# A change to a kernel

A Trainium2 kernel in raw Bass. Each change is traced through the code before it is run; then its result is given, and at the end why.

## The inputs

From the reference program:

~~~python
kernel_name = 'mk_seq_preln_d1_jaxref_r8_a20de1'
~~~

The reference program's inputs, by name, type and shape:

~~~text
L0_attn_x: float32 [8, 512, 128]
L0_attn_Wq: float32 [128, 128]
L0_attn_bq: float32 [128]
L0_attn_Wk: float32 [128, 128]
L0_attn_bk: float32 [128]
L0_attn_Wv: float32 [128, 128]
L0_attn_bv: float32 [128]
L0_attn_Wo: float32 [128, 128]
L0_attn_bo: float32 [128]
L0_ffn_Wqkv: float32 [6, 128, 3072]
L0_ffn_q_scale: float32 [6, 64]
L0_ffn_k_scale: float32 [6, 64]
L0_ffn_Wo: float32 [6, 1024, 128]
L0_ffn_ln_g: float32 [6, 128]
L0_ffn_ln_b: float32 [6, 128]
L0_ffn_W1: float32 [6, 128, 682]
L0_ffn_b1: float32 [6, 682]
L0_ffn_W2: float32 [6, 341, 128]
L0_ffn_b2: float32 [6, 128]
~~~

## The kernel

This version passes the check below. Parts that the changes do not touch are left out, as marked.

~~~python
from contextlib import ExitStack
import numpy as np
import concourse.bass as bass
from concourse import mybir
F32 = mybir.dt.float32
BF16 = mybir.dt.bfloat16
ACT = mybir.ActivationFunctionType
ALU = mybir.AluOpType
AX = mybir.AxisListType.X
P = 128
NSEQ, SEQ, DIM = 8, 512, 128
TOK = NSEQ * SEQ
HEADS = 16
EPS = 1e-5
HD1, PADH = 8, 32
GROUPS = HEADS * PADH // P
HPG = P // PADH
QB = SEQ // P
UNITS = GROUPS * QB * HPG
SETS = UNITS // HPG
UNIT_LIST = [(g, b, i) for g in range(GROUPS) for b in range(QB) for i in range(HPG)]
TR_LAG, PV_LAG = 4, 6
N_PROBS = 8
WO_AT, RES_LN_AT, X_LN_AT, Q_AT, K_AT, V_AT, DIAG_AT = 8, 11, 17, 24, 27, 30, 42
V_STEP = 3
DEPTH, HD, WIN = 6, 64, 32
INNER = HEADS * HD
PAIRS = HEADS // 2
HALF_HD = HD // 2
QHEADS = P // HALF_HD
QUADS = HEADS // QHEADS
TOKS = SEQ // 2
STEPS = 2 * QUADS
BLK = 2 * WIN
KEYS = BLK + WIN
NBLK = SEQ // BLK
NB = TOKS // BLK
QK_SCALE = 8.0
DIM_INNER = int(DIM * 4 * 2 / 3)
CHUNKS = [(c, min(P, DIM_INNER - c)) for c in range(0, DIM_INNER, P)]
NC = len(CHUNKS)
MASKED = 1e30
def wait(eng, sem, value):
    if not (isinstance(value, int) and value <= 0):
        eng.wait_ge(sem, value)
def build_stage1(nc, d, res_sb, u_sb):
    with ExitStack() as st:
        def sb(name, shape, dt=F32):
            return st.enter_context(nc.sbuf_tensor(name, shape, dt))
        def sem(name):
            return st.enter_context(nc.semaphore(name))
        bank = [st.enter_context(nc.psum_tensor(f"s1_bank{i}", [P, 512], F32)) for i in range(8)]
# ... lines 53 to 83 left out
        names = ("loaded const_ready mask_ready ln_mean ln_xc ln_sq ln_var ln_log ln_rstd ln_xn proj_done q_ready k_ready "
                 "v_ready diag_done score_done max_done exp_done rden_done probs_done tr_done pt_vector pt_scalar "
                 "pv_done y_ready wo_done res_done").split()
        S = {n: sem("s1_" + n) for n in names}
# ... lines 88 to 93 left out
        def seq_of(t, s):
            return t[:, bass.ds(s * SEQ, SEQ)]
        def sequences(eng, prepare, unit, finish):
            def units(s, par, first=False, last=False):
                for t in range(UNITS):
                    unit(s, par, t, first, last)
# ... lines 100 to 108 left out
        def behind(s, par, t, lag, first):
            u = t - lag
            if u >= UNITS or (u < 0 and first):
                return None
            return (s, par, u) if u >= 0 else (s - 1, 1 - par, UNITS + u)
        def on_vector(u):
            return u % HPG == 0
        def pt(u):
            return S["pt_vector"] if on_vector(u) else S["pt_scalar"]
        def pt_count(s, u):
            if on_vector(u):
                return s * SETS + (u // HPG + 1)
            return s * (SETS * (HPG - 1)) + (u // HPG * (HPG - 1) + u % HPG)
        @block.sync
        def _(sp):
            for dst, src in loads:
                sp.dma_start(dst, src).then_inc(S["loaded"], 16)
        @block.gpsimd
        def _(pool):
            pool.memset(mean_w[:, :], 1.0 / DIM).then_inc(S["const_ready"], 1)
            pool.memset(eps[:, :], EPS).then_inc(S["const_ready"], 1)
            def normalise(s, u):
                n = P * (UNIT_LIST[u][1] + 1)
                pool.wait_ge(S["rden_done"], s * UNITS + (u + 1))
                row = probs[:, u % N_PROBS, 0:n]
                nc.gpsimd.tensor_tensor(row, row, rden[:, u:u + 1].to_broadcast([P, n]), ALU.mult)\
                  .then_inc(S["probs_done"], 1)
            with pool.Fori(0, NSEQ) as s:
                for u in range(UNITS):
                    normalise(s, u)
        def copy_out(eng_wait, copy, s, u, first):
            nb, of_set = UNIT_LIST[u][1] + 1, u // HPG
            eng_wait(S["tr_done"], s * UNITS + (u + 1))
            if not (first and of_set < 2):
                eng_wait(S["pv_done"], s * SETS + (of_set - 1))
            return copy(probs_t[:, of_set % 2, u % HPG, 0:nb, :].rearrange("p b q -> p (b q)"),
                        tr_bank[u % 2][:, 0:nb * P])
# ... lines 146 to 148 left out
            def square(k):
                act.wait_ge(S["ln_xc"], k + 1)
                nc.scalar.activation(sq[:, :], xc[:, :], ACT.Square).then_inc(S["ln_sq"], 1)
            def inverse_std(k):
                act.wait_ge(S["ln_var"], k + 1)
                nc.scalar.activation(rstd[:, :], proj_bank[:, :], ACT.Ln, bias=eps[:, 0:1]).then_inc(S["ln_log"], 1)
                act.wait_ge(S["ln_log"], k + 1)
                nc.scalar.activation(rstd[:, :], rstd[:, :], ACT.Exp, scale=-0.5).then_inc(S["ln_rstd"], 1)
            def keys(s, par):
                act.wait_ge(S["proj_done"], s * (2 + QB) + 2)
                nc.scalar.activation(k_t[:, par, :], proj_bank[:, :], ACT.Identity, bias=bk[:, 0:1])\
                  .then_inc(S["k_ready"], 1)
            def prepare(s, par, k):
                act.wait_ge(S["loaded"], n_loaded)
                act.preload_act_table_set("natural_log_exp_and_others")
                square(k)
                inverse_std(k)
                keys(s, par)
            def finish(s, k):
                square(k)
                inverse_std(k)
# ... lines 170 to 204 left out
        def _(dve):
# ... lines 206 to 208 left out
            def centre(k, src):
                wait(dve, S["ln_xn"], k)
                dve.wait_ge(S["ln_mean"], k + 1)
                nc.vector.tensor_tensor(xc[:, :], src, proj_bank[:, :], ALU.subtract).then_inc(S["ln_xc"], 1)
            def divide(k, dst):
                dve.wait_ge(S["ln_rstd"], k + 1)
                nc.vector.tensor_tensor(dst, xc[:, :], rstd[:, :], ALU.mult).then_inc(S["ln_xn"], 1)
            def queries(s):
                dve.wait_ge(S["proj_done"], s * (2 + QB) + 1)
                nc.vector.tensor_scalar(q_t[:, :], proj_bank[:, :], bq[:, 0:1], -float(HD1) ** -0.5, ALU.add, ALU.mult)\
                  .then_inc(S["q_ready"], 1)
            def values(s, par, b):
                dve.wait_ge(S["proj_done"], s * (2 + QB) + (2 + b + 1))
                nc.vector.tensor_tensor(v[:, par, b, :], proj_bank[:, :], bv[:, :], ALU.add).then_inc(S["v_ready"], 1)
            def diag(s, par, h):
                dve.wait_ge(S["q_ready"], s + 1)
                nc.vector.tensor_scalar(q_diag[:, par, h, :], q_t[:, :], own_rows[:, h:h + 1], None, ALU.mult)\
                  .then_inc(S["diag_done"], 1)
            def residual(s):
                dve.wait_ge(S["wo_done"], s + 1)
                nc.vector.scalar_tensor_tensor(seq_of(res_sb, s), proj_bank[:, :], bo[:, 0:1], seq_of(x_sb, s),
                                               ALU.add, ALU.add).then_inc(S["res_done"], 1)
            def prepare(s, par, k):
                centre(k, seq_of(x_sb, s))
                divide(k, xn[:, :])
                queries(s)
                for b in range(QB):
                    values(s, par, b)
                for h in range(HEADS):
                    diag(s, par, h)
            def finish(s, k):
                residual(s)
                dve.wait_ge(S["res_done"], s + 1)
                centre(k, seq_of(res_sb, s))
                divide(k, seq_of(u_sb, s))
# ... lines 244 to 278 left out
        def _(pe):
# ... lines 280 to 282 left out
            def mean(src):
                nc.tensor.matmul(proj_bank[:, :], mean_w[:, :], src, start=True, stop=True).then_inc(S["ln_mean"], 1)
            def var(k):
                pe.wait_ge(S["ln_sq"], k + 1)
                nc.tensor.matmul(proj_bank[:, :], mean_w[:, :], sq[:, :], start=True, stop=True).then_inc(S["ln_var"], 1)
            def project(w, ready, count):
                pe.wait_ge(ready, count)
                nc.tensor.matmul(proj_bank[:, :], w[:, :], xn[:, :], start=True, stop=True).then_inc(S["proj_done"], 1)
            def values(s, b):
                if b == 0:
                    pe.wait_ge(S["k_ready"], s + 1)
                else:
                    pe.wait_ge(S["v_ready"], s * QB + b)
                nc.tensor.matmul(proj_bank[:, :], xn[:, b * P:(b + 1) * P], wv[:, :], start=True, stop=True)\
                  .then_inc(S["proj_done"], 1)
            def output(s):
                pe.wait_ge(S["y_ready"], s * GROUPS + GROUPS)
                for g in range(GROUPS):
                    last = nc.tensor.matmul(proj_bank[:, :], wo[:, g, :], y_t[:, g, :],
                                            start=(g == 0), stop=(g == GROUPS - 1))
                last.then_inc(S["wo_done"], 1)
            def prepare(s, par, k):
                mean(seq_of(x_sb, s))
                var(k)
                project(wq, S["ln_xn"], k + 1)
                project(wk, S["q_ready"], s + 1)
                for b in range(QB):
                    values(s, b)
            def finish(s, k):
                output(s)
                pe.wait_ge(S["res_done"], s + 1)
                mean(seq_of(res_sb, s))
                var(k)
                pe.wait_ge(S["ln_xn"], k + 1)
            def unit(s, par, t, first, last):
# ... lines 318 to 330 left out
                if of:
                    us, _, u = of
                    pe.wait_ge(S["probs_done"], us * UNITS + (u + 1))
                    if u >= 2:
                        pe.wait_ge(pt(u - 2), pt_count(us, u - 2))
# ... lines 336 to 368 left out
                if t < UNITS and not last:
                    if t == X_LN_AT:
                        if first:
                            pe.wait_ge(S["v_ready"], QB)
                        else:
                            pe.wait_ge(S["ln_log"], 2 * s + 1)
                        mean(seq_of(x_sb, s + 1))
# ... lines 376 to 381 left out
                    if t >= V_AT and (t - V_AT) % V_STEP == 0 and (t - V_AT) // V_STEP < QB:
                        values(s + 1, (t - V_AT) // V_STEP)
            sequences(pe, prepare, unit, finish)
V_UNITS = [(half, j) for half in range(2) for j in range(NBLK)]
V_PER_STEP = len(V_UNITS) // STEPS
LAG_MIX, LAG_NORM, LAG_SCORE, LAG_VALUE = 1, 2, 3, 4
WO_STEP = LAG_VALUE
LN_STEP = WO_STEP + 1
POOL_Q = [(head, head // 2) for head in range(1, QHEADS)]
VECTOR_Q = [(0, 0)] + [(head, 1 - head // 2) for head in range(QHEADS)]
LN_SCALE = 2.0 ** 16
NORM_FLOOR = 1e-24
def build_stage2(nc, d, res_sb, u_sb, out, depth):
    with ExitStack() as st:
        def sb(name, shape, dt=F32):
            return st.enter_context(nc.sbuf_tensor(name, shape, dt))
        def sem(name):
            return st.enter_context(nc.semaphore(name))
        proj_ps = st.enter_context(nc.psum_tensor("s2_proj", [P, 2, 2, TOKS], F32))
        bank = [st.enter_context(nc.psum_tensor(f"s2_bank{i}", [P, 512], F32)) for i in range(2, 8)]
        ss_bank, score_bank, v_bank, y_bank = bank[0], bank[1:3], bank[3:5], bank[5]
        up_bank = [tuple(proj_ps[:, i, :, :].rearrange("p a t -> p (a t)") for i in range(2)),
                   (score_bank[0][:, :], score_bank[1][:, :]), (v_bank[0][:, :], v_bank[1][:, :])]
        wqk = sb("s2_wqk", [P, QUADS, 4, P])
        wv = sb("s2_wv", [P, INNER])
        wo = sb("s2_wo", [P, PAIRS, DIM])
        qk_scale = sb("s2_qk_scale", [P, 4])
        w1 = sb("s2_w1", [P, 2 * DIM_INNER])
        w2 = sb("s2_w2", [P, NC, DIM])
        vec = sb("s2_vec", [P, 2 + 2 * NC + 1])
        ln_g, ln_b, b2 = vec[:, 0:1], vec[:, 1:2], vec[:, 2 + 2 * NC:3 + 2 * NC]
        rot_cos = sb("s2_cos", [P, 2, 2, SEQ])
        rot_sin = sb("s2_sin", [P, 2, 2, SEQ])
        ident = sb("s2_ident", [P, P])
        ident_b = sb("s2_ident_b", [P, P], BF16)
        band_b = sb("s2_band_b", [P, 2, NB * KEYS], BF16)
        same_head = sb("s2_same_head", [P, P])
        mean_w = sb("s2_mean_w", [P, P])
        eps = sb("s2_eps", [P, 1])
        ln_shift = sb("s2_ln_shift", [P, 1])
        xs = sb("s2_xs", [P, WIN + SEQ])
        v = sb("s2_v", [P, 2, NBLK, INNER // 2])
        sq = sb("s2_sq", [P, 2, 2, 2, TOKS])
        by_sin = sb("s2_by_sin", [P, 2, 2, TOKS])
        rotated = sb("s2_rotated", [P, 2, 2, 2, TOKS])
        inv_norm = sb("s2_inv_norm", [P, 2, 2, TOKS])
        q_diag = sb("s2_q_diag", [P, 2, 2, NB, 2, BLK])
        k_t = sb("s2_k", [P, 2, 2, WIN + SEQ])
        neg_max = sb("s2_neg_max", [P, 2, 2, NB])
        den = sb("s2_den", [P, 2, 2, NB])
        rden = sb("s2_rden", [P, 2, 2, NB])
        probs = sb("s2_probs", [P, 2, 2, NB, KEYS])
        probs_t = sb("s2_probs_t", [P, 2, NB, 2, BLK])
        y_t = sb("s2_y", [P, PAIRS, SEQ])
        xf = sb("s2_xf", [P, SEQ])
        xc = sb("s2_xc", [P, SEQ])
        rstd = sb("s2_rstd", [P, SEQ])
        xa = sb("s2_xa", [P, TOK])
        v_flat = v[:, :, :, :].rearrange("p a b n -> p (a b n)")
        gate = [v_flat[:, c * SEQ:(c + 1) * SEQ] for c in range(NC)]
        hid = [[v_flat[:, c * SEQ:(c + 1) * SEQ] for c in range((par + 1) * NC, (par + 2) * NC)] for par in range(2)]
        names = ("const_in consts cast zeroed attn_w ffn_w tables xs_in proj_done sq_done sqadd_done prod_done "
                 "add_done ss_done guard_done log_done inv_done norm_done qd_done score_done max_done exp_done "
                 "rden_done probs_done tr_done pt_done v_mm v_done pv_done y_done wo_done attn_res "
                 "xf_in f_mean f_xc f_sq f_var f_log f_rstd f_xn f_xa f_up f_gate f_hid f_down ffn_res "
                 "sum_done stored").split()
        S = {n: sem("s2_" + n) for n in names}
        N_ATTN_DMA, N_FFN_DMA = 6, 3
        NQP = len(POOL_Q)
        block = st.enter_context(nc.Block())
        def seq_of(t, s):
            return t[:, bass.ds(s * SEQ, SEQ)]
        def steps(eng, l, body):
            for p in range(STEPS):
                body(l, 0, p, True)
            with eng.Fori(1, NSEQ) as s:
                for p in range(STEPS):
                    body(l, s, p, False)
            for p in range(WO_STEP + 1):
                body(l, NSEQ, p, False)
        def live(s, p, lag, first):
            if first:
                return p >= lag
            return p < lag if isinstance(s, int) else True
        def step_no(l, s, p):
            return l * (NSEQ * STEPS) + s * STEPS + p
        def place(p, lag):
            m = (p - lag) % STEPS
            return m // 2, m % 2, m % 2
        @block.sync
        def _(sp):
            sp.dma_start(ident[:, :], d["c_ident"]).then_inc(S["const_in"], 16)
            sp.dma_start(by_sin[:, :, :, :].rearrange("p a b t -> p (a b t)")[:, 0:2 * NB * KEYS], d["c_band"])\
              .then_inc(S["const_in"], 16)
            sp.dma_start(same_head[:, :], d["c_same_head"]).then_inc(S["const_in"], 16)
            sp.wait_ge(S["zeroed"], 3)
            def layer(l, first):
                def of_layer(name):
                    a = d[name]
                    return (a[0:1] if first else a[bass.ds(l, 1)]).rearrange("o p n -> (o p) n")
                if not first:
                    sp.wait_ge(S["attn_res"], l * NSEQ)
                for dst, src in ((wqk[:, :, :, :].rearrange("p a b n -> p (a b n)"), of_layer("f_wqk")),
                                 (wv[:, :], of_layer("f_wv")),
                                 (wo[:, :, :].rearrange("p a n -> p (a n)"), of_layer("f_wo")),
                                 (qk_scale[:, :], of_layer("f_qk_scale")),
                                 (rot_cos[:, :, 0, :], d["c_cos"]), (rot_sin[:, :, 0, :], d["c_sin"])):
                    sp.dma_start(dst, src).then_inc(S["attn_w"], 16)
                def shifted(s):
                    at = s * SEQ if isinstance(s, int) else sp.snap(s * SEQ)
                    if not isinstance(s, int):
                        sp.wait_ge(S["proj_done"], step_no(l, s, 0))
                    sp.dma_start(xs[0:64, WIN:WIN + SEQ], u_sb[0:64, bass.ds(at, SEQ)]).then_inc(S["xs_in"], 16)
                    sp.dma_start(xs[64:128, WIN + 1:WIN + SEQ], u_sb[64:128, bass.ds(at, SEQ - 1)])\
                      .then_inc(S["xs_in"], 16)
                def shifted_ffn(s):
                    at = s * SEQ if isinstance(s, int) else sp.snap(s * SEQ)
                    sp.wait_ge(S["attn_res"], l * NSEQ + s + 1)
                    sp.dma_start(xf[0:64, :], u_sb[0:64, bass.ds(at, SEQ)]).then_inc(S["xf_in"], 16)
                    sp.dma_start(xf[64:128, 1:SEQ], u_sb[64:128, bass.ds(at, SEQ - 1)]).then_inc(S["xf_in"], 16)
                if not first:
                    sp.wait_ge(S["ffn_res"], (l - 1) * NSEQ + 1)
                shifted(0)
                if not first:
                    sp.wait_ge(S["ffn_res"], l * NSEQ)
                for dst, src in ((w1[:, :], of_layer("f_w1")),
                                 (w2[:, :, :].rearrange("p a n -> p (a n)"), of_layer("f_w2")),
                                 (vec[:, :], of_layer("f_vec"))):
                    sp.dma_start(dst, src).then_inc(S["ffn_w"], 16)
                with sp.Fori(1, NSEQ) as s:
                    shifted(s)
                    shifted_ffn(s - 1)
                shifted_ffn(NSEQ - 1)
            layer(0, True)
            if depth > 1:
                with sp.Fori(1, depth) as l:
                    layer(l, False)
            sp.wait_ge(S["sum_done"], 1)
            sp.dma_start(out, res_sb[:, :]).then_inc(S["stored"], 16)
            sp.wait_ge(S["stored"], 16)
        def write_q(eng, p, head, half):
            par = place(p, LAG_NORM)[2]
            src = slice(HALF_HD * head, HALF_HD * (head + 1))
            row = HD * half + HALF_HD * (head % 2)
            return eng.tensor_tensor(
                q_diag[row:row + HALF_HD, par, head // 2, :, head % 2, :],
                rotated[src, par, 0, half, :].rearrange("p (b q) -> p b q", q=BLK),
                inv_norm[src, par, 0, :].rearrange("p (b q) -> p b q", q=BLK), ALU.mult)
        def write_k(eng, p, pair, half):
            quad, toks, par = place(p, LAG_NORM)
            src, dst = slice(HD * pair, HD * (pair + 1)), slice(HD * half, HD * (half + 1))
            at = WIN + toks * TOKS
            return eng.tensor_tensor(k_t[dst, quad % 2, pair, at:at + TOKS], rotated[src, par, 1, half, :],
                                     inv_norm[src, par, 1, :], ALU.mult)
        @block.gpsimd
        def _(pool):
            pool.memset(xs[:, 0:WIN + 1], 0.0).then_inc(S["zeroed"], 1)
            pool.memset(xf[:, 0:1], 0.0).then_inc(S["zeroed"], 1)
            pool.memset(k_t[:, :, :, 0:WIN], 0.0).then_inc(S["zeroed"], 1)
            pool.memset(q_diag[:, :, :, :, :, :].rearrange("p a b c h q -> p (a b c h q)"), 0.0).then_inc(S["consts"], 1)
            pool.memset(mean_w[:, :], 1.0 / DIM).then_inc(S["consts"], 1)
            pool.memset(eps[:, :], EPS).then_inc(S["consts"], 1)
            pool.memset(ln_shift[:, :], 0.5 * float(np.log(LN_SCALE))).then_inc(S["consts"], 1)
            pool.wait_ge(S["consts"], 4)
            def step(l, s, p, first):
                n = step_no(l, s, p)
                def rotate(half):
                    par = place(p, LAG_MIX)[2]
                    nc.gpsimd.tensor_tensor(rotated[:, par, :, half, :], rotated[:, par, :, half, :],
                                            by_sin[:, :, 1 - half, :], (ALU.subtract, ALU.add)[half])\
                      .then_inc(S["add_done"], 1)
                def normalise(h, written):
                    m, par = n - LAG_SCORE, place(p, LAG_SCORE)[2]
                    if written is not None:
                        pool.wait_ge(S["qd_done"], written)
                    pool.wait_ge(S["rden_done"], 2 * m + (h + 1))
                    part = probs[:, par, h, :, :]
                    by = rden[:, par, h, :].unsqueeze(2).to_broadcast([P, NB, KEYS])
                    nc.gpsimd.tensor_tensor(part, part, by, ALU.mult).then_inc(S["probs_done"], 1)
                norm, score = live(s, p, LAG_NORM, first), live(s, p, LAG_SCORE, first)
                def write(i, before, count):
                    m = n - LAG_NORM
                    if before:
                        pool.wait_ge(S[before], count)
                    write_q(nc.gpsimd, p, *POOL_Q[i]).then_inc(S["qd_done"], 1)
                if live(s, p, LAG_MIX, first):
                    m, par = n - LAG_MIX, place(p, LAG_MIX)[2]
                    if not (first and p <= LAG_NORM):
                        pool.wait_ge(S["qd_done"], NQP * (m - 1))
                    pool.wait_ge(S["sq_done"], m + 1)
                    nc.gpsimd.tensor_tensor(sq[:, par, :, 0, :], sq[:, par, :, 0, :], sq[:, par, :, 1, :], ALU.add)\
                      .then_inc(S["sqadd_done"], 1)
                    pool.wait_ge(S["prod_done"], 2 * m + 2)
                    rotate(0)
                    rotate(1)
                if norm:
                    m = n - LAG_NORM
                    pool.wait_ge(S["inv_done"], m + 1)
                    if not (first and p < LAG_NORM + 2):
                        pool.wait_ge(S["score_done"], 2 * m - 2)
                    write(0, "add_done", 2 * (m + (2 if live(s, p, LAG_MIX, first) else 1)))
                if score:
                    normalise(0, NQP * (n - LAG_NORM) + 1 if norm else NQP * step_no(l, s, 0))
                if norm:
                    write(1, *(("probs_done", 2 * (n - LAG_SCORE) + 1) if score else ("qd_done", NQP * m + 1)))
                if score:
                    normalise(1, NQP * (n - LAG_NORM) + 2 if norm else None)
                if norm:
                    write(2, *(("probs_done", 2 * (n - LAG_SCORE) + 2) if score else ("qd_done", NQP * m + 2)))
            with pool.Fori(0, depth) as l:
                pool.wait_ge(S["attn_w"], l * (16 * N_ATTN_DMA) + 16 * N_ATTN_DMA)
                for half in (1, 0):
                    for i in range(2):
                        by = qk_scale[:, 2 * i + half:2 * i + half + 1].to_broadcast([P, SEQ])
                        for t in (rot_cos, rot_sin):
                            nc.gpsimd.tensor_tensor(t[:, i, half, :], t[:, i, 0, :], by, ALU.mult)\
                              .then_inc(S["tables"], 1)
                    if half:
                        pool.wait_ge(S["tables"], l * 8 + 4)
                steps(pool, l, step)
        @block.scalar
        def _(act):
            act.wait_ge(S["consts"], 4)
            def v_unit(l, s, p, i):
                q = p * V_PER_STEP + i
                half, j = V_UNITS[q]
                act.wait_ge(S["v_mm"], (l * NSEQ + s) * len(V_UNITS) + (q + 1))
                nc.scalar.activation(v[0:KEYS, half, j, :], v_bank[i][0:KEYS, :], ACT.Copy).then_inc(S["v_done"], 1)
            def centred_square(f):
                act.wait_ge(S["f_xc"], f + 1)
                nc.scalar.activation(rstd[:, :], xc[:, :], ACT.Square).then_inc(S["f_sq"], 1)
            def inverse_std(f):
                act.wait_ge(S["f_var"], f + 1)
                nc.scalar.activation(rstd[:, :], ss_bank[:, :], ACT.Ln, bias=eps[:, 0:1]).then_inc(S["f_log"], 1)
                act.wait_ge(S["f_log"], f + 1)
                nc.scalar.activation(rstd[:, :], rstd[:, :], ACT.Exp, scale=-0.5).then_inc(S["f_rstd"], 1)
            def step(l, s, p, first):
                n = step_no(l, s, p)
                full = live(s, p, 0, first)
                if p == 0:
                    act.preload_act_table_set("natural_log_exp_and_others")
                f = l * NSEQ + s - 1
                ln = full and not first
                if live(s, p, LAG_VALUE, first):
                    m = n - LAG_VALUE
                    if not (first and p == LAG_VALUE):
                        act.wait_ge(S["pv_done"], m)
                    for h in range(2):
                        act.wait_ge(S["tr_done"], 2 * m + (h + 1))
                        nc.scalar.activation(
                            probs_t[0:KEYS, h, :, :, :].rearrange("p b h q -> p (b h q)"),
                            score_bank[h][0:KEYS, :], ACT.Copy).then_inc(S["pt_done"], 1)
                if full:
                    v_unit(l, s, p, 0)
                if ln and p == LN_STEP + 1:
                    centred_square(f)
                if ln and p == LN_STEP + 2:
                    inverse_std(f)
                if live(s, p, LAG_SCORE, first):
                    m, par = n - LAG_SCORE, place(p, LAG_SCORE)[2]
                    if not (first and p < LAG_SCORE + 2):
                        act.wait_ge(S["tr_done"], 2 * m - 2)
                    for h in range(2):
                        act.wait_ge(S["max_done"], 2 * m + (h + 1))
                        for b in range(NB):
                            last = nc.scalar.activation(probs[:, par, h, b, :],
                                                        score_bank[h][:, b * KEYS:(b + 1) * KEYS], ACT.Exp,
                                                        scale=-1.0, bias=neg_max[:, par, h, b:b + 1],
                                                        accum_out=den[:, par, h, b:b + 1])
                        last.then_inc(S["exp_done"], 1)
                if full:
                    v_unit(l, s, p, 1)
                if live(s, p, LAG_MIX, first):
                    m, par = n - LAG_MIX, place(p, LAG_MIX)[2]
                    act.wait_ge(S["guard_done"], m + 1)
                    nc.scalar.activation(inv_norm[:, par, :, :], inv_norm[:, par, :, :], ACT.Ln, scale=LN_SCALE)\
                      .then_inc(S["log_done"], 1)
                    act.wait_ge(S["log_done"], m + 1)
                    nc.scalar.activation(inv_norm[:, par, :, :], inv_norm[:, par, :, :], ACT.Exp, scale=-0.5,
                                         bias=ln_shift[:, 0:1]).then_inc(S["inv_done"], 1)
                if full:
                    act.wait_ge(S["proj_done"], n + 1)
                    if not (first and p < 2):
                        act.wait_ge(S["ss_done"], n - 1)
                    nc.scalar.activation(sq[:, place(p, 0)[2], :, :, :], proj_ps[:, :, :, :], ACT.Square)\
                      .then_inc(S["sq_done"], 1)
                if live(s, p, LAG_VALUE, first):
                    m = n - LAG_VALUE
                    quad, half, _ = place(p, LAG_VALUE)
                    act.wait_ge(S["pv_done"], m + 1)
                    if p == LAG_VALUE and not first:
                        act.wait_ge(S["wo_done"], l * NSEQ + s)
                    nc.scalar.activation(y_t[:, 2 * quad:2 * quad + 2, half * TOKS:(half + 1) * TOKS],
                                         y_bank[:, :].rearrange("p (a t) -> p a t", a=2), ACT.Copy)\
                      .then_inc(S["y_done"], 1)
            def ffn_gate(f):
                for c, (_, m) in enumerate(CHUNKS):
                    act.wait_ge(S["f_up"], f * NC + (c + 1))
                    nc.scalar.activation(gate[c][0:m, :], up_bank[c][1][0:m, :], ACT.Gelu,
                                         bias=vec[0:m, 2 + NC + c:3 + NC + c]).then_inc(S["f_gate"], 1)
            with act.Fori(0, depth) as l:
                steps(act, l, step)
                f = l * NSEQ + NSEQ - 1
                centred_square(f)
                inverse_std(f)
                act.wait_ge(S["ffn_w"], l * (16 * N_FFN_DMA) + 16 * N_FFN_DMA)
                with act.Fori(0, NSEQ) as s:
                    ffn_gate(l * NSEQ + s)
        @block.vector
        def _(dve):
            dve.wait_ge(S["const_in"], 48)
            nc.vector.tensor_copy(ident_b[:, :], ident[:, :]).then_inc(S["cast"], 1)
            nc.vector.tensor_copy(band_b[:, :, :].rearrange("p a k -> p (a k)"),
                                  by_sin[:, :, :, :].rearrange("p a b t -> p (a b t)")[:, 0:2 * NB * KEYS])\
              .then_inc(S["cast"], 1)
            dve.wait_ge(S["consts"], 4)
            dve.wait_ge(S["cast"], 2)
            def centre(f):
                dve.wait_ge(S["f_mean"], f + 1)
                nc.vector.tensor_tensor(xc[:, :], xf[:, :], ss_bank[:, :], ALU.subtract).then_inc(S["f_xc"], 1)
            def divide(l, s):
                f = l * NSEQ + s
                dve.wait_ge(S["f_rstd"], f + 1)
                nc.vector.tensor_tensor(xc[:, :], xc[:, :], rstd[:, :], ALU.mult).then_inc(S["f_xn"], 1)
                dve.wait_ge(S["ffn_w"], l * (16 * N_FFN_DMA) + 16 * N_FFN_DMA)
                dve.wait_ge(S["f_xn"], f + 1)
                nc.vector.tensor_scalar(seq_of(xa, s), xc[:, :], ln_g, ln_b, ALU.mult, ALU.add).then_inc(S["f_xa"], 1)
            def step(l, s, p, first):
                n = step_no(l, s, p)
                ln = live(s, p, 0, first) and not first
                if ln and p == LN_STEP + 1:
                    centre(l * NSEQ + s - 1)
                norm, score = live(s, p, LAG_NORM, first), live(s, p, LAG_SCORE, first)
                def least(h):
                    m, par = n - LAG_SCORE, place(p, LAG_SCORE)[2]
                    dve.wait_ge(S["score_done"], 2 * m + (h + 1))
                    nc.vector.tensor_reduce(neg_max[:, par, h, :],
                                            score_bank[h][:, 0:NB * KEYS].rearrange("p (b k) -> p b k", k=KEYS),
                                            AX, ALU.min).then_inc(S["max_done"], 1)
                def inverse_sum(h):
                    m, par = n - LAG_SCORE, place(p, LAG_SCORE)[2]
                    dve.wait_ge(S["exp_done"], 2 * m + (h + 1))
                    nc.vector.reciprocal(rden[:, par, h, :], den[:, par, h, :]).then_inc(S["rden_done"], 1)
                if score:
                    least(0)
                if norm:
                    m = n - LAG_NORM
                    dve.wait_ge(S["inv_done"], m + 1)
                    dve.wait_ge(S["add_done"], 2 * m + 2)
                    if not (first and p < LAG_NORM + 2):
                        dve.wait_ge(S["score_done"], 2 * m - 2)
                    for c in range(2):
                        write_k(nc.vector, p, 0, c)
                if score:
                    least(1)
                if norm:
                    for c in range(2):
                        write_k(nc.vector, p, 1, c)
                if score:
                    inverse_sum(0)
                if norm:
                    for head, c in VECTOR_Q[:2]:
                        write_q(nc.vector, p, head, c)
                if live(s, p, LAG_MIX, first):
                    m, par = n - LAG_MIX, place(p, LAG_MIX)[2]
                    dve.wait_ge(S["ss_done"], m + 1)
                    if not (first and p < LAG_MIX + 2):
                        dve.wait_ge(S["norm_done"], m - 1)
                        dve.wait_ge(S["qd_done"], NQP * (m - 1))
                    nc.vector.tensor_scalar(inv_norm[:, par, :, :].rearrange("p a t -> p (a t)"), ss_bank[:, :],
                                            NORM_FLOOR, None, ALU.max).then_inc(S["guard_done"], 1)
                if score:
                    inverse_sum(1)
                if norm:
                    for head, c in VECTOR_Q[2:]:
                        last = write_q(nc.vector, p, head, c)
                    last.then_inc(S["norm_done"], 1)
                if not first and p == WO_STEP:
                    r = l * NSEQ + s
                    dve.wait_ge(S["wo_done"], r)
                    nc.vector.tensor_tensor(seq_of(u_sb, s - 1), y_bank[:, :], seq_of(u_sb, s - 1), ALU.add)\
                      .then_inc(S["attn_res"], 1)
                if ln and p == LN_STEP + 2:
                    divide(l, s - 1)
                if live(s, p, 0, first):
                    _, half, par = place(p, 0)
                    toks = slice(half * TOKS, (half + 1) * TOKS)
                    dve.wait_ge(S["sq_done"], n + 1)
                    if not (first and p < 2):
                        dve.wait_ge(S["norm_done"], n - 1)
                        dve.wait_ge(S["qd_done"], NQP * (n - 1))
                    nc.vector.tensor_tensor(rotated[:, par, :, :, :], proj_ps[:, :, :, :], rot_cos[:, :, :, toks],
                                            ALU.mult).then_inc(S["prod_done"], 1)
                    if not (first and p == 0):
                        dve.wait_ge(S["add_done"], 2 * n)
                    nc.vector.tensor_tensor(by_sin[:, :, :, :], proj_ps[:, :, :, :], rot_sin[:, :, :, toks],
                                            ALU.mult).then_inc(S["prod_done"], 1)
            def ffn_hidden(f, par):
                for c, (_, m) in enumerate(CHUNKS):
                    dve.wait_ge(S["f_gate"], f * NC + (c + 1))
                    nc.vector.scalar_tensor_tensor(hid[par][c][0:m, :], up_bank[c][0][0:m, :], vec[0:m, 2 + c:3 + c],
                                                   gate[c][0:m, :], ALU.add, ALU.mult).then_inc(S["f_hid"], 1)
            def ffn_add(f, s):
                dve.wait_ge(S["f_down"], f + 1)
                nc.vector.scalar_tensor_tensor(seq_of(u_sb, s), y_bank[:, :], b2, seq_of(u_sb, s),
                                               ALU.add, ALU.add).then_inc(S["ffn_res"], 1)
            with dve.Fori(0, depth) as l:
                dve.wait_ge(S["tables"], l * 8 + 8)
                steps(dve, l, step)
# ... lines 791 to 805 left out
        def _(pe):
# ... lines 807 to 809 left out
            def v_unit(l, s, p, i, first):
                q = p * V_PER_STEP + i
                half, j = V_UNITS[q]
                if not (first and p == 0):
                    pe.wait_ge(S["v_done"], (l * NSEQ + s) * len(V_UNITS) + (q - V_PER_STEP + 1))
                nc.tensor.matmul(v_bank[i][0:KEYS, :], xs[:, j * BLK:j * BLK + KEYS],
                                 wv[:, half * (INNER // 2):(half + 1) * (INNER // 2)], start=True, stop=True)\
                  .then_inc(S["v_mm"], 1)
            def ffn_mean(f):
                pe.wait_ge(S["xf_in"], f * 32 + 32)
                nc.tensor.matmul(ss_bank[:, :], mean_w[:, :], xf[:, :], start=True, stop=True).then_inc(S["f_mean"], 1)
            def ffn_var(f):
                pe.wait_ge(S["f_sq"], f + 1)
                nc.tensor.matmul(ss_bank[:, :], mean_w[:, :], rstd[:, :], start=True, stop=True)\
                  .then_inc(S["f_var"], 1)
            def step(l, s, p, first):
                n = step_no(l, s, p)
                full = live(s, p, 0, first)
                if full and p > 0:
                    v_unit(l, s, p, 0, first)
                if live(s, p, LAG_SCORE, first):
                    m = n - LAG_SCORE
                    quad, half, par = place(p, LAG_SCORE)
                    pe.wait_ge(S["norm_done"], m + 1)
                    pe.wait_ge(S["qd_done"], NQP * (m + 1))
                    for h in range(2):
                        if not (first and p == LAG_SCORE):
                            pe.wait_ge(S["pt_done"], 2 * m + (h - 1))
                        nc.tensor.matmul(score_bank[h][:, 0:NB * KEYS], ident_b[:, :], band_b[:, half, :],
# ... lines 839 to 850 left out
                if not first and p == WO_STEP:
                    pe.wait_ge(S["y_done"], step_no(l, s, 0))
                    for a in range(PAIRS):
                        last = nc.tensor.matmul(y_bank[:, :], wo[:, a, :], y_t[:, a, :],
                                                start=(a == 0), stop=(a == PAIRS - 1))
                    last.then_inc(S["wo_done"], 1)
                if full:
                    v_unit(l, s, p, 1, first)
                if live(s, p, LAG_MIX, first):
                    m = n - LAG_MIX
                    pe.wait_ge(S["sqadd_done"], m + 1)
                    if not (first and p == LAG_MIX):
                        pe.wait_ge(S["guard_done"], m)
                    if full and not first and p == LN_STEP + 1:
# ... lines 865 to 867 left out
                    for i in range(2):
                        last = nc.tensor.matmul(ss_bank[:, i * TOKS:(i + 1) * TOKS], same_head[:, :],
                                                sq[:, place(p, LAG_MIX)[2], i, 0, :], start=True, stop=True)
                    last.then_inc(S["ss_done"], 1)
                if full:
# ... lines 873 to 880 left out
                    last.then_inc(S["proj_done"], 1)
                if live(s, p, LAG_VALUE, first):
                    m = n - LAG_VALUE
                    quad, half, _ = place(p, LAG_VALUE)
                    of = l * NSEQ + s - (1 if p < LAG_VALUE else 0)
                    cols = quad // 2
                    pe.wait_ge(S["pt_done"], 2 * m + 2)
# ... lines 888 to 901 left out
                    last.then_inc(S["pv_done"], 1)
                if live(s, p, LAG_SCORE, first):
                    m, par = n - LAG_SCORE, place(p, LAG_SCORE)[2]
                    for h in range(2):
                        pe.wait_ge(S["probs_done"], 2 * m + (h + 1))
                        for b in range(NB):
                            last = nc.tensor.transpose(score_bank[h][0:KEYS, b * P:(b + 1) * P], probs[:, par, h, b, :],
                                                       ident[:, :])
                        last.then_inc(S["tr_done"], 1)
                if full and not first and p in (LN_STEP, LN_STEP + 1):
                    pe.wait_ge(S["guard_done"], n)
                    (ffn_mean if p == LN_STEP else ffn_var)(l * NSEQ + s - 1)
            def ffn_up(f, s, c):
                at, m = CHUNKS[c]
                for i in range(2):
                    last = nc.tensor.matmul(up_bank[c][i][0:m, :], w1[:, i * DIM_INNER + at:i * DIM_INNER + at + m],
                                            seq_of(xa, s), start=True, stop=True)
                last.then_inc(S["f_up"], 1)
            def ffn_down(f, par, first=False):
                if not first:
                    pe.wait_ge(S["ffn_res"], f)
                for c, (_, m) in enumerate(CHUNKS):
                    pe.wait_ge(S["f_hid"], f * NC + (c + 1))
                    last = nc.tensor.matmul(y_bank[:, :], w2[0:m, c, :], hid[par][c][0:m, :],
                                            start=(c == 0), stop=(c == NC - 1))
                last.then_inc(S["f_down"], 1)
            def ffn_step(f, s, par, first=False):
                pe.wait_ge(S["f_xa"], f + 1)
                for c in range(NC):
                    pe.wait_ge(S["f_hid"], (f - 1) * NC + (c + 1))
                    ffn_up(f, s, c)
                ffn_down(f - 1, 1 - par, first)
# ... lines 934 to 949 left out
def program(nc, d, out, depth=DEPTH):
    with ExitStack() as ctx:
        res_sb = ctx.enter_context(nc.sbuf_tensor("res", [P, TOK], F32))
        u_sb = ctx.enter_context(nc.sbuf_tensor("u", [P, TOK], F32))
        build_stage1(nc, d, res_sb, u_sb)
        build_stage2(nc, d, res_sb, u_sb, out, depth)
def shape_constants():
# ... lines 957 to 959 left out
    t = np.arange(SEQ, dtype=f32)
    angle = (t[:, None] * inv_freq[None, :]).astype(f32).astype(np.float64)
    base = ((half + f32(0.4 * HD)) / f32(1.4 * HD)).astype(f32)
    power = ((t - SEQ // 2) / f32(WIN // 2)).astype(f32)
    scale = np.power(base[None, :].astype(np.float64), power[:, None].astype(np.float64))
    cos, sin = np.cos(angle), np.sin(angle)
    def table(a):
        return np.concatenate([a.T] * QHEADS, axis=0)
    rot_cos = np.stack([-QK_SCALE * table(cos * scale), table(cos / scale)], axis=1).astype(f32)
    rot_sin = np.stack([-QK_SCALE * table(sin * scale), table(sin / scale)], axis=1).astype(f32)
    causal = np.where(np.arange(P)[None, :] > np.arange(P)[:, None], f32(MASKED), f32(0))
    q, k = np.arange(BLK)[:, None], np.arange(KEYS)[None, :]
    band = np.where((k >= q) & (k <= q + WIN), f32(0), f32(MASKED))
    band = np.tile(band[None, :, None, None, :], (2, 1, 2, NB, 1))
    band[:, :, 0, 0, :WIN] = MASKED
    heads = np.arange(P) // HALF_HD
    return {
        "c_ident": np.eye(P, dtype=f32), "c_causal": causal.astype(f32),
        "c_band": band.reshape(P, 2 * NB * KEYS).astype(f32), "c_cos": rot_cos, "c_sin": rot_sin,
        "c_own_rows": (np.arange(P)[:, None] // HD1 == np.arange(HEADS)[None, :]).astype(f32),
        "c_same_head": (heads[:, None] == heads[None, :]).astype(f32),
    }
def lay_out(i):
    def pad_heads(w):
        w = np.asarray(w)
        w = w.reshape(w.shape[:-1] + (HEADS, HD1))
        return np.pad(w, [(0, 0)] * (w.ndim - 1) + [(0, PADH - HD1)]).reshape(w.shape[:-2] + (HEADS * PADH,))
# ... lines 987 to 990 left out
    def four(s, half):
        return np.tile(s[:, half * HALF_HD:(half + 1) * HALF_HD], (1, QHEADS))
# ... lines 993 to 995 left out
    arrays = {
        "x": np.asarray(i["L0_attn_x"]).reshape(TOK, DIM).T,
        "a_wq": np.asarray(i["L0_attn_Wq"]), "a_wk": np.asarray(i["L0_attn_Wk"]), "a_wv": pad_heads(i["L0_attn_Wv"]),
        "a_wo": wo.reshape(GROUPS, P, DIM).transpose(1, 0, 2),
        "a_bq": np.asarray(i["L0_attn_bq"])[:, None], "a_bk": np.asarray(i["L0_attn_bk"])[:, None],
        "a_bv": pad_heads(i["L0_attn_bv"]), "a_bo": np.asarray(i["L0_attn_bo"])[:, None],
        "f_wqk": qk_all.reshape(DEPTH, DIM, QUADS * 4 * P),
        "f_wv": np.asarray(i["L0_ffn_Wqkv"])[:, :, 2 * INNER:],
# ... lines 1004 to 1007 left out
        "f_w2": w2.reshape(DEPTH, NC, P, DIM).transpose(0, 2, 1, 3).reshape(DEPTH, P, NC * DIM),
        "f_vec": np.concatenate([np.asarray(i["L0_ffn_ln_g"])[:, :, None], np.asarray(i["L0_ffn_ln_b"])[:, :, None],
                                 b1.transpose(0, 2, 1), np.asarray(i["L0_ffn_b2"])[:, :, None]], axis=2),
    }
    arrays.update(shape_constants())
    return {k: np.ascontiguousarray(v) for k, v in arrays.items()}
def kernel(**inputs):
    import concourse.bacc as bacc
    from concourse.bass_utils import run_bass_kernel_spmd
    arrays = lay_out(inputs)
    nc = bacc.Bacc("TRN2", target_bir_lowering=False, num_devices=1)
    d = {k: nc.dram_tensor(k, a.shape, mybir.dt.from_np(a.dtype), kind="ExternalInput").ap() for k, a in arrays.items()}
    out = nc.dram_tensor("out", (P, TOK), F32, kind="ExternalOutput").ap()
    program(nc, d, out)
    r = run_bass_kernel_spmd(nc, [arrays], core_ids=[0])
    return np.ascontiguousarray(r.results[0]["out"].T).reshape(NSEQ, SEQ, DIM)
~~~

## The check

Each version is built for the chip and then run in the instruction-level simulator with its race detector on. The run must end, and the outputs must be finite and agree with the reference within bounds. A version can fail by a data race, a semaphore race, a deadlock, NaN or inf, wrong values, a read of memory that it has not written, or a refusal by the build. The simulator fills memory that was never written with NaN and refuses most reads of bytes that still belong to an earlier tile. The race detector takes semaphore waits and drains, with what follows from them, as order. Queue order serves between TensorE's matmuls and transposes, except in the row-tile case below; on another engine it does not order a compute instruction's write after an earlier compute instruction's read, whatever the distance. It also counts as data races, when nothing orders them, two engines on one PSUM bank and 32-partition quadrant, reads included; two matmuls from different row tiles of one tiling mode into one bank and quadrant; and two Pool instructions in which different Q7 cores both read or both write the same 16 partitions, the cores being counted from each operand's start partition. A wait on an engine's compute instruction covers its earlier compute instructions. Most reads of SBUF or PSUM bytes last written under another tensor's name are refused, padding included.

## Change 1, to the kernel above

~~~diff
--- before.py
+++ after.py
@@ -579,15 +579,16 @@
                     pool.wait_ge(S["inv_done"], m + 1)
                     if not (first and p < LAG_NORM + 2):
                         pool.wait_ge(S["score_done"], 2 * m - 2)
-                    write(0, "add_done", 2 * (m + (2 if live(s, p, LAG_MIX, first) else 1)))
                 if score:
-                    normalise(0, NQP * (n - LAG_NORM) + 1 if norm else NQP * step_no(l, s, 0))
+                    normalise(0, None if live(s, p, LAG_MIX, first) else NQP * step_no(l, s, 0))
                 if norm:
-                    write(1, *(("probs_done", 2 * (n - LAG_SCORE) + 1) if score else ("qd_done", NQP * m + 1)))
+                    write(0, *(("probs_done", 2 * (n - LAG_SCORE) + 1) if score else
+                               ("add_done", 2 * (m + (2 if live(s, p, LAG_MIX, first) else 1)))))
                 if score:
-                    normalise(1, NQP * (n - LAG_NORM) + 2 if norm else None)
+                    normalise(1, NQP * (n - LAG_NORM) + 1 if norm else None)
                 if norm:
-                    write(2, *(("probs_done", 2 * (n - LAG_SCORE) + 2) if score else ("qd_done", NQP * m + 2)))
+                    write(1, *(("probs_done", 2 * (n - LAG_SCORE) + 2) if score else ("qd_done", NQP * m + 1)))
+                    write(2, "qd_done", NQP * m + 2)
             with pool.Fori(0, depth) as l:
                 pool.wait_ge(S["attn_w"], l * (16 * N_ATTN_DMA) + 16 * N_ATTN_DMA)
                 for half in (1, 0):
~~~

### Trace

1. The diff has one hunk, in stage 2's Pool `step`.
   - `write(0, "add_done", ...)` leaves its place before `normalise(0)`.
   - `normalise(0)` now waits on nothing extra when mix is live, otherwise on `qd_done >= NQP * step_no(l, s, 0)`.
   - `write(0)` follows it, waiting on `probs_done` when score is live and on `add_done` otherwise.
   - `normalise(1)` waits for `NQP*(n-LAG_NORM)+1`.
   - `write(1)` waits on the second `probs_done`, or on `NQP*m+1`.
   - `write(2)` waits on `NQP*m+2`.
   - Buffers touched are `q_diag`, `probs`, `rotated`, `inv_norm` and `rden`. There are no new operands, shapes or space.

2. Constants: QHEADS = 128/32 = 4, QUADS = 4, STEPS = 8, NQP = len(POOL_Q) = 3. Only Pool's `write` increments `qd_done`, three times per norm step. Vector's `write_q` ends in `norm_done`. After the writes for step m, `qd_done` is 3(m+1).

3. First trips, s = 0. At p = 2 only mix and norm are live, with m = 0. `write(0)` takes the `add_done >= 4` branch, and the two rotates of mix m = 1 bring it to 4. `write(1)` waits for 1 and `write(2)` for 2, each already issued. At p = 3 score begins, and mix is live, so `normalise(0)` takes None.

4. Does `normalise(0)` with None run beside the previous step's `write(2)` on different Q7 cores? `write_q` shifts partitions: head 1 reads from 32, and heads 2 and 3 read from 64 and 96 and write rows 64 and 96. The Trainium skill's GPSIMD page says consecutive Pool instructions do not order the cores. In a middle trip with n = 20, the mix part has `pool.wait_ge(S["qd_done"], NQP * (m - 1))` with m = 19, so it waits for 54. Step 19's norm m is 17, and its last write makes 3*18 = 54. That wait closes the question. The preceding rotates cover all 128 partitions from start 0, as the normalise does, so their cores match.

5. The rest of the middle trip, n = 20: `normalise(0)` makes `probs_done` 2*17+1 = 35, and `write(0)` waits for 35. That completion also covers the rotates. `normalise(1)` waits for 3*18+1 = 55, which is `write(0)`. `write(1)` waits for `probs_done` 36, and `write(2)` for 56. Each differently placed neighbour is separated.

6. Does the later `write(0)` form a cycle with other engines in the main loop? `normalise(0)` needs `rden_done` 35, from Vector's `inverse_sum(0)`. Vector's earlier waits there are `score_done`, `inv_done` and `add_done`, with no current `qd_done`. PE's score matmuls for m = 17 wait for `qd_done` 54, from the previous step. Vector's `qd_done >= 3*(n-1)` = 57 comes after both `inverse_sum` calls, so it can be met. The unprinted PE lines between are left out; the printed ones show no cycle.

7. Last trips: `steps` ends with `body(l, NSEQ, p, False)` for p = 0..4. There `s` is the int 8, so `live` returns `p < lag`. At p = 0, mix, norm and score are all live. n = 64, norm m = 62, and its writes bring `qd_done` to 3*63 = 189.

8. At p = 1, mix is `1 < 1`, False; norm is `1 < 2`, True; score is `1 < 3`, True. What does `normalise(0)` wait for? Since mix is not live, it takes `NQP * step_no(l, s, 0)` = 3*(0 + 8*8 + 0) = 192. Norm m is 65-2 = 63, whose three writes carry the count from 189 to 192. Those are `write(0)`, `write(1)` and `write(2)` of this same step, and all stand after `normalise(0)` in Pool's program. Pool therefore waits at 189 for increments that only it would issue later.

9. Is there another source of the missing three? None in the printed code: `qd_done` is incremented only in `write`. In the old text this fallback served only when norm was not live, at p = 2, after 192 had been reached. The new condition tests mix rather than norm and so reaches p = 1 one step early.

10. Consequences: PE at p = 2 needs `qd_done` 3*(63+1) = 192 for its last score and stops. ACT and Vector follow. No branch avoids p = 1, so layer 0 stops here on every schedule. The traced Pool neighbours show no earlier race. The forecast is a hang at the end of layer 0's attention, with Pool waiting for 192 at a count of 189.

Verdict before the run: it deadlocks (chance of passing: 2 in 100).

### Result

The version deadlocked.

~~~text
DeadlockException: Deadlock detected!
simulate(): machine quiescent with 20 timeline(s) still parked — deadlock:
  core 0 I-11159: parked on SemWait { wait: SyncWait { sync_type: semaphore, id: 150, ant_name: Some("s2_probs_done"), wait_mode: sem_ge_reg, wait_value: None, wait_reg: Some("PE_tmp_11156") }, receive_overhead_ns: 29 }
  core 0 I-7604: parked on SemWait { wait: SyncWait { sync_type: semaphore, id: 158, ant_name: Some("s2_attn_res"), wait_mode: sem_ge_imm, wait_value: Some(8), wait_reg: None }, receive_overhead_ns: 0 }
  core 0 I-8316: parked on SemWait { wait: SyncWait { sync_type: semaphore, id: 145, ant_name: Some("s2_qd_done"), wait_mode: sem_ge_reg, wait_value: None, wait_reg: Some("Pool_tmp_8312") }, receive_overhead_ns: 8 }
  core 0 I-9060: parked on SemWait { wait: SyncWait { sync_type: semaphore, id: 151, ant_name: Some("s2_tr_done"), wait_mode: sem_ge_reg, wait_value: None, wait_reg: Some("Activation_tmp_9042") }, receive_overhead_ns: 8 }
[cut]
~~~

## Trying a fix

Step 8 found this fault: Pool's parked `s2_qd_done` wait matches its 192 against 189, though the message prints no register value. `normalise(0)` should wait for the previous step's last write, `NQP * (n - LAG_NORM)`: 189 at p = 1, 192 at p = 2.

~~~diff
--- before.py
+++ after.py
@@ -581,5 +581,5 @@
                         pool.wait_ge(S["score_done"], 2 * m - 2)
                 if score:
-                    normalise(0, None if live(s, p, LAG_MIX, first) else NQP * step_no(l, s, 0))
+                    normalise(0, None if live(s, p, LAG_MIX, first) else NQP * (n - LAG_NORM))
                 if norm:
                     write(0, *(("probs_done", 2 * (n - LAG_SCORE) + 1) if score else
~~~

In layer 0's tail, n is 65 and 66, so the waits become 189 and 192, both counts of writes already issued. They still separate `normalise(0)` from the previous step's `write(2)`, whose cores are counted from another start partition. Trips with mix live keep their earlier `qd_done` wait. The remaining risk is a race in the reordered writes that the deadlock hid; their chain through `probs_done` and `qd_done` appears complete, so a pass is likely. Chance of passing: 93 in 100.

The patched version passed the check.

The run confirms that the 189 wait at p = 1 ends the deadlock, and that no race or wrong value stood behind it in the simulator; the patched version was not run on a chip. The patch cures the fault. It keeps the change's whole new order and gives up no overlap: at p = 2 the count is still 192, and trips with mix live still add no wait.

## Why change 1 failed

The rule comes from the code: a wait cannot be met by increments that stand behind it on the same queue. Before the change, `normalise(0)` took its count from the current step's `write(0)`, issued just ahead of it, whenever norm was live; the fallback to `step_no(l, s, 0)` was left to tail steps with norm dead. A chip would hang too, since the Trainium skill's page on debugging hangs names unsatisfiable semaphore waits as a cause; not run there.

The trace in hindsight. The forecast was right. Step 8 decided it, and step 9 rules out another source of increments. Step 10 is false in one detail: it has PE stop at p = 2 on `qd_done` 192, but PE stops at p = 1, where its transposes for m = 62 wait for `probs_done` 125 from the blocked `normalise(0)`. Step 4 is false where it says that `write_q` shifts partitions for the heads it names: Pool's three writes read from 32, 64 and 96 and write the same rows, and their cores differ from the normalise's only because cores are counted from each operand's start partition. The runs fit step 6, which rested partly on left-out PE lines: once the tail wait was mended, the reordered writes formed no cycle. Step 4's closure for steps with mix live, by `NQP * (m - 1)` = 54, fits the patched version, which still gives None there.

To carry over. When instructions on one queue are reordered around a wait, evaluate the wait's count in every kind of step, the first and last ones included, where the stages come live or go dead one by one, and check that every increment it needs from its own queue is issued ahead of it.
